# A change to a kernel

A Trainium2 kernel in raw Bass. Each change is traced through the code before it is run; then its result is given, and at the end why.

## The inputs

From the reference program:

~~~python
kernel_name = 'mk_vit_tower_cls_d1_tok_img512_r4_7e84dc'
~~~

The reference program's inputs, by name, type and shape:

~~~text
x: float32 [16, 96, 96, 3]
cls_tok: float32 [1, 1, 128]
L0_tok_conv_w: float32 [16, 16, 15, 128]
L0_tok_conv_b: float32 [128]
L0_tok_gamma: float32 [128]
L0_tok_beta: float32 [128]
L0_tok_dense_w: float32 [128, 128]
L0_tok_dense_b: float32 [128]
L0_attn_Wqkv: float32 [384, 128]
L0_attn_gamma: float32 [384]
L0_attn_beta: float32 [384]
L0_attn_Wproj: float32 [128, 128]
L0_attn_bproj: float32 [128]
L0_ffn_router_w: float32 [128, 8]
L0_ffn_w1: float32 [8, 128, 512]
L0_ffn_b1: float32 [8, 512]
L0_ffn_w2: float32 [8, 512, 128]
L0_ffn_b2: float32 [8, 128]
L0_ffn_gamma: float32 [8, 128]
L0_ffn_beta: float32 [8, 128]
~~~

## The kernel

This version passes the check below. Parts that the changes do not touch are left out, as marked.

~~~python
from contextlib import ExitStack
import numpy as np
import concourse.bass as bass
from concourse import mybir
F32 = mybir.dt.float32
BF16 = mybir.dt.bfloat16
F32R = mybir.dt.float32r
ALU = mybir.AluOpType
ACT = mybir.ActivationFunctionType
AX = mybir.AxisListType
B, IMG, CH, PATCH, D = 16, 96, 3, 16, 128
SIDE = IMG // PATCH
NP = SIDE * SIDE
NT = NP + 1
TOK = B * NT
PTOK = B * NP
TILES = -(-TOK // 128)
PAD = TILES * 128
HEADS, HD = 8, 16
E, F = 8, 512
FT = F // 128
BANK = 512
CUTS = ((0, BANK), (BANK, TOK))
PCUTS = ((0, BANK), (BANK, PTOK))
XROW = (IMG + 2) * CH
RNE = float(2 ** 23)
TIE = float(2 ** -22)
CAP = 4.0
V_B1, V_B2, V_CONVB, V_TG, V_TB, V_DENSEB, V_AG, V_AB, V_BPROJ, V_CLS, NV = 0, 32, 40, 41, 42, 43, 44, 47, 50, 51, 52
C_ID, C_CENTRE, C_NOT_LAST, C_NOT_FIRST, C_EVEN, C_ODD, C_RANK, C_TOP, C_BOTTOM, C_EPS, C_KEEP, CN = \
    0, 128, 256, 257, 258, 259, 260, 268, 269, 270, 273, 275
EPS = (1e-3, 1e-5, 1e-6)
# ... lines 33 to 49 left out
    def __init__(self, eng, sem):
        self.eng, self.sem, self.n = eng, sem, 0
    def mark(self, ins):
        self.n += 1
        ins.then_inc(self.sem, 1)
    def wait(self):
        self.eng.wait_ge(self.sem, self.n)
    def then(self, ins):
        self.mark(ins)
        self.wait()
def vit_layer(nc, consts, x, cls_tok, conv_w, conv_b, tok_g, tok_b, dense_w, dense_b, wqkv, attn_g, attn_b,
              wproj, bproj, router_w, w1, b1, w2, b2, ffn_g, ffn_b, out):
    with ExitStack() as ctx:
        def sb(name, shape, dt=F32):
            return ctx.enter_context(nc.sbuf_tensor(name, shape, dt))
        def sem(name):
            return ctx.enter_context(nc.semaphore(name))
        cst = sb("cst", [128, CN])
        ident = cst[:, C_ID:C_ID + 128]
        centre = cst[:, C_CENTRE:C_CENTRE + 128]
        evens = cst[:, C_KEEP:C_KEEP + 2]
        identb = sb("identb", [128, 128], BF16)
        ones = sb("ones", [128, 1])
        twos = sb("twos", [128, 128])
        vec = sb("vec", [64, 128])
        vecT = sb("vecT", [128, NV])
        vecC = sb("vecC", [128, NV])
        dw = sb("dw", [128, D])
        dwg = sb("dwg", [128, 2, D])
        c0 = sb("c0", [128, 2])
# ... lines 80 to 90 left out
        H = sb("H", [128, B, NT])
        Hc = sb("Hc", [128, B, NT])
        wt = sb("wt", [128, 4, D])
        wtT = sb("wtT", [128, 5, D])
# ... lines 95 to 105 left out
        A = sb("A", [128, 4, B // 2, 2 * NT], BF16)
# ... lines 107 to 109 left out
        rw = sb("rw", [128, E])
        L = sb("L", [128, TILES, E])
# ... lines 112 to 126 left out
        with ExitStack() as scope:
            def room(name, shape, dt=F32):
                return scope.enter_context(nc.sbuf_tensor(name, shape, dt))
# ... lines 130 to 132 left out
            XT = room("XT", [128, 8, PTOK])
# ... lines 134 to 145 left out
        with ExitStack() as scope:
            pre = scope.enter_context(nc.sbuf_tensor("pre", [128, 3, TOK], F32))
            pre2 = scope.enter_context(nc.sbuf_tensor("pre2", [128, 3, TOK], F32))
            spk = scope.enter_context(nc.sbuf_tensor("spk", [128, TOK], F32))
            spk2 = scope.enter_context(nc.sbuf_tensor("spk2", [128, TOK], F32))
            av0 = scope.enter_context(nc.sbuf_tensor("av0", [128, 4, 4, NT], F32))
            av = scope.enter_context(nc.sbuf_tensor("av", [128, B, NT], F32))
        hs = sb("hs", [128, 2, FT, TOK], F32R)
        X3p = sb("X3p", [128, 2, TOK], F32R)
        PS = ctx.enter_context(nc.psum_tensor("PS", [128, 8, BANK], F32))
        def wide(bank, cols):
            return PS[:, bank:bank + 2, :].rearrange("p b n -> p (b n)")[:, 0:cols]
        def halves(bank):
            return PS[:, bank:bank + 2, 0:TOK // 2]
        def in_halves(row):
            return row.rearrange("p (h n) -> p h n", h=2)
        def tile5(bank, t, rows=128):
            return PS[0:rows, bank + t // 4, (t % 4) * 128:(t % 4) * 128 + 128]
        s_cst, s_x, s_vec = sem("s_cst"), [sem("s_x0"), sem("s_x1")], sem("s_vec")
        s_halo_rows = sem("s_halo_rows")
        s_w = [sem(f"s_shift{i}") for i in range(5)]
        s_whalo, s_wt, s_dw, s_rw, s_w1, s_w2, s_gb = (sem(n) for n in
                                                      ("s_whalo", "s_wt", "s_dw", "s_rw", "s_w1", "s_w2", "s_gb"))
        pads = sem("pads")
        wpads = sem("wpads")
        tails = sem("tails")
        halo_ok = sem("halo_ok")
        px_act, px_dve = sem("px_act"), sem("px_dve")
        xt_ps, xt_act, xt_dve = sem("xt_ps"), sem("xt_act"), sem("xt_dve")
        small_ps, small_sb = sem("small_ps"), sem("small_sb")
        wk_ok, conv_ps, y_ok, sq_ok = sem("wk_ok"), sem("conv_ps"), sem("y_ok"), sem("sq_ok")
        dense_ok = sem("dense_ok")
# ... lines 178 to 195 left out
        dve_own, pool_own, act_own = sem("dve_own"), sem("pool_own"), sem("act_own")
        def gather(copy, k):
            m, c = k // 3, k % 3
            pix = xin[:, 1 + 8 * m:9 + 8 * m, CH:CH + IMG * CH].rearrange("p r (j w c) -> p j r w c", w=PATCH, c=CH)
            return copy(own_px[:, k, :, :].rearrange("p j (r w) -> p j r w", w=PATCH), pix[:, :, :, :, c])
        block = ctx.enter_context(nc.Block())
        @block.sync
        def _(sp):
            bands = x.rearrange("b (i r) w c -> (b i) r (w c)", r=PATCH)
            for m in range(2):
                nc.sync.dma_start(xin[:, 1 + 8 * m:9 + 8 * m, CH:CH + IMG * CH],
                                  bands[:, 8 * m:8 * m + 8, :]).then_inc(s_x[m], 16)
            nc.sync.dma_start(cst[:, :], consts).then_inc(s_cst, 16)
            sp.wait_ge(pads, 2)
            nc.sync.dma_start(xin[1:96, 0, CH:CH + IMG * CH], bands[0:95, PATCH - 1, :]).then_inc(s_halo_rows, 16)
            nc.sync.dma_start(xin[0:95, PATCH + 1, CH:CH + IMG * CH], bands[1:96, 0, :]).then_inc(s_halo_rows, 16)
            wq = conv_w.rearrange("i j c d -> (i j) (c d)")
            sp.wait_ge(wpads, 4)
            for s, step in ((0, 0), (1, 1), (2, -1), (3, PATCH), (4, -PATCH)):
                cols = slice(3 * s * D, (3 * s + 3) * D)
                if step == 0:
                    nc.sync.dma_start(wsh[:, 0, :, :], wq[:, cols].rearrange("(m q) n -> q m n", m=2)).then_inc(s_w[s], 16)
                    continue
                for m in range(2):
                    lo, hi = max(0, 128 * m + step), min(256, 128 * m + 128 + step)
                    nc.sync.dma_start(wsh[lo - step - 128 * m:hi - step - 128 * m, s, m, :],
                                      wq[lo:hi, cols]).then_inc(s_w[s], 16)
            nc.sync.dma_start(wt[:, 0:3, :], wqkv.rearrange("(k p) c -> p k c", p=128)).then_inc(s_wt, 16)
            nc.sync.dma_start(wt[:, 3, :], wproj).then_inc(s_wt, 16)
            nc.sync.dma_start(dw[:, :], dense_w).then_inc(s_dw, 16)
            nc.sync.dma_start(rw[:, :], router_w).then_inc(s_rw, 16)
            sides = (conv_w[:, 0, 3:6, :], conv_w[:, PATCH - 1, 6:9, :], conv_w[0, :, 9:12, :], conv_w[PATCH - 1, :, 12:15, :])
            for s, w in enumerate(sides):
                nc.sync.dma_start(wk[16 * s:16 * s + 16, 6:8, :], w[:, 0:3:2, :]).then_inc(s_whalo, 16)
                nc.sync.dma_start(wk[64 + 16 * s:80 + 16 * s, 6, :], w[:, 1, :]).then_inc(s_whalo, 16)
            nc.sync.dma_start(gbc[:, :, :].rearrange("p e d -> p (e d)"),
                              ffn_g.rearrange("e d -> (e d)").partition_broadcast(128)).then_inc(s_gb, 16)
            nc.sync.dma_start(fb[:, :], ffn_b).then_inc(s_gb, 16)
            for half in range(2):
                if half:
                    sp.wait_ge(w1_low, E // 2)
                    sp.wait_ge(w2_cen, E // 2)
                else:
                    sp.wait_ge(xt_ps, 16)
                four = slice(half * E // 2, (half + 1) * E // 2)
                nc.sync.dma_start(raw[:, 1, :, :].rearrange("p e (f d) -> p e f d", d=D),
                                  w2[four].rearrange("e (f p) d -> p e f d", p=128)).then_inc(s_w2, 16)
                nc.sync.dma_start(raw[:, 0, :, :], w1[four].rearrange("e p f -> p e f")).then_inc(s_w1, 16)
            def fill(e, slot):
                one = e if isinstance(e, int) else bass.ds(e, 1)
                src = parts[:, e, :, :] if isinstance(e, int) else parts[:, bass.ds(e, 1), :, :].rearrange("p o k f -> p (o k) f")
                nc.sync.dma_start(slot_w[:, slot, 0:2, :].bitcast(F32), src[:, 0:2, :].bitcast(F32)).then_inc(w1_slot[slot], 16)
                nc.sync.dma_start(slot_w[:, slot, 2:4, :].bitcast(F32), src[:, 2:4, :].bitcast(F32)).then_inc(w2_slot[slot], 16)
                nc.sync.dma_start(b1s[:, slot, :], vecT[:, bass.ds(e * FT + V_B1, FT)]).then_inc(b1_slot[slot], 16)
# ... lines 250 to 264 left out
            for t in range(TILES):
                sp.wait_ge(out_ok, t + 1)
                n = min(128, TOK - 128 * t)
                nc.sync.dma_start(rows[128 * t:128 * t + n, :], acc[0:n, t, :]).then_inc(s_out, 16)
            sp.wait_ge(s_out, 16 * TILES)
        @block.gpsimd
        def _(pool):
            for row, v in ((V_B1, b1.rearrange("e (f p) -> (e f) p", p=128)), (V_B2, b2),
                           (V_CONVB, conv_b.rearrange("(a d) -> a d", a=1)), (V_TG, tok_g.rearrange("(a d) -> a d", a=1)),
                           (V_TB, tok_b.rearrange("(a d) -> a d", a=1)), (V_DENSEB, dense_b.rearrange("(a d) -> a d", a=1)),
                           (V_AG, attn_g.rearrange("(k d) -> k d", d=D)), (V_AB, attn_b.rearrange("(k d) -> k d", d=D)),
                           (V_BPROJ, bproj.rearrange("(a d) -> a d", a=1)), (V_CLS, cls_tok.rearrange("a b d -> (a b) d"))):
                nc.gpsimd.dma_start(vec[row:row + v.shape[0], :], v).then_inc(s_vec, 16)
            xw = xin[:, :, :].rearrange("p r (w c) -> p r w c", c=CH)
            pool.wait_ge(pads, 3)
            pool.wait_ge(s_cst, 16)
            pool.wait_ge(s_x[0], 16)
            pool.wait_ge(s_x[1], 16)
# ... lines 283 to 289 left out
            for side, row, mask in ((2, 0, C_TOP), (3, PATCH + 1, C_BOTTOM)):
                for c in range(CH):
                    nc.gpsimd.tensor_scalar(
                        halo[:, :, c, side, :],
                        xw[:, row, 1:IMG + 1, c].rearrange("p (j w) -> p j w", w=PATCH),
                        cst[0:96, mask:mask + 1], None, ALU.mult).then_inc(halo_ok, 1)
            pool.wait_ge(small_sb, 2)
            pool.wait_ge(tails, 8)
            nc.gpsimd.tensor_scalar(H[:, :, 0], sq[:, 0:B], 0.0, vecT[:, V_CLS:V_CLS + 1], ALU.mult, ALU.add).then_inc(h_ok, 1)
            nc.gpsimd.tensor_scalar(Hc[:, :, 0], sq[:, 0:B], 0.0, vecC[:, V_CLS:V_CLS + 1], ALU.mult, ALU.add).then_inc(h_ok, 1)
            left = wtT[:, :, :]
            for part in range(2):
# ... lines 302 to 321 left out
            def low(e, f, begin=False):
                pool.wait_ge(hi_ok, e * FT + (f + 1))
                if not begin:
                    pool.wait_ge(mm2_done, e * FT + (f + 1 - FT))
                nc.gpsimd.tensor_tensor(hs[:, 1, f, :], rel[:, f % 2, :], hs[:, 0, f, :].bitcast(F32),
                                        ALU.subtract).then_inc(lo_pool, 1)
            def add(e):
                pool.wait_ge(z_ok, e + 2)
                gamma = gbc[:, e:e + 1, :] if isinstance(e, int) else gbc[:, bass.ds(e, 1), :]
                nc.gpsimd.tensor_tensor(zg[:, :, :], z[:, :, :], gamma.to_broadcast([128, TILES, D]), ALU.mult).then_inc(zg_ok, 1)
                pool.wait_ge(zg_ok, e + 1)
                pool.wait_ge(acc_ok, e + 1)
                nc.gpsimd.tensor_tensor(acc[:, :, :], acc[:, :, :], zg[:, :, :], ALU.add).then_inc(acc_ok, 1)
            def window(e, begin=False, end=False):
                low(e, 3, begin)
                if not begin:
                    add(e - 1)
                if not end:
                    low(e + 1, 1)
# ... lines 341 to 347 left out
        @block.tensor
        def _(pe):
            pe.wait_ge(s_cst, 16)
            pe.wait_ge(s_vec, 160)
            nc.tensor.transpose(PS[:, 4, 0:NV], vec[0:NV, :], ident[0:NV, 0:NV]).then_inc(small_ps, 1)
            def turn(k, half):
                n = 2 * k + half
                if n >= 4:
                    pe.wait_ge(xt_act if half == 0 else xt_dve, n // 2 - 1)
                for j in range(3):
                    pj = 3 * half + j
                    if k < 6:
                        pix, rows = own_px[:, k, pj, :], 128
                    elif k == 6:
                        pix, rows = halo[:, pj, 0:2, :, :].rearrange("p c s i -> p (c s i)"), 128
                    else:
                        pix, rows = halo[:, pj, 2, :, :].rearrange("p s i -> p (s i)"), 64
                    mm = nc.tensor.transpose(PS[0:rows, n % 4, 96 * j:96 * j + 96], pix, ident[0:96, 0:96])
                mm.then_inc(xt_ps, 1)
            for k in range(6):
                pe.wait_ge(px_act if k % 3 == 0 else px_dve, 1 + k // 3 if k % 3 == 0 else k - k // 3)
                for half in range(2):
                    turn(k, half)
            pe.wait_ge(small_sb, 1)
            nc.tensor.matmul(PS[:, 4, 128:128 + NV], centre, vecT[:, :], start=True, stop=True).then_inc(small_ps, 1)
            pe.wait_ge(halo_ok, 12)
            for k in (6, 7):
                for half in range(2):
                    turn(k, half)
            for k in range(8):
                if k == 2:
                    pe.wait_ge(s_wt, 32)
                    for v in range(4):
                        mm = nc.tensor.transpose(PS[:, 5, 128 * v:128 * v + 128], wt[:, v, :], ident)
                    mm.then_inc(small_ps, 1)
                    pe.wait_ge(s_dw, 16)
                    pe.wait_ge(small_sb, 2)
                    nc.tensor.matmul(PS[:, 4, 200:201], dw[:, :], vecT[:, V_TB:V_TB + 1], start=True, stop=True).then_inc(small_ps, 1)
                    pe.wait_ge(small_sb, 4)
                    nc.tensor.matmul(PS[:, 4, 202:203], centre, c0[:, 0:1], start=True, stop=True).then_inc(small_ps, 1)
                pe.wait_ge(wk_ok, k + 1)
                pe.wait_ge(xt_act, k + 1)
                pe.wait_ge(xt_dve, k + 1)
                rows = 128 if k < 7 else 64
                for n, (a, b) in enumerate(PCUTS):
                    mm = nc.tensor.matmul(PS[:, 6 + n, 0:b - a], wkc[0:rows, k, :], XT[0:rows, k, a:b],
                                          start=(k == 0), stop=(k == 7))
            mm.then_inc(conv_ps, 1)
            def squares(n, bank):
                pe.wait_ge(sq_ok, n)
                for t in range(TILES):
                    mm = nc.tensor.matmul(PS[:, bank, t:t + 1], sq[:, 128 * t:128 * t + 128], ones[:, :], start=True, stop=True)
                mm.then_inc(var_ps, 1)
            def spread(n, bank):
                for t in range(TILES):
                    pe.wait_ge(diag_ok, TILES * (n - 1) + t + 1)
                    mm = nc.tensor.matmul(tile5(bank, t), twos[:, :], diag[:, t, :], start=True, stop=True)
                mm.then_inc(bc_ps, 1)
# ... lines 406 to 408 left out
                for n, (a, b) in enumerate(PCUTS):
                    mm = nc.tensor.matmul(PS[:, 2 * v + n, 0:b - a], dwg[:, v, :], ysb[:, a:b], start=True, stop=True)
                mm.then_inc(t_ps, 1)
            squares(1, 6)
            pe.wait_ge(small_sb, 5)
            spread(1, 4)
            squares(2, 6)
# ... lines 416 to 424 left out
            def scores(rnd, banks):
                for p in range(4):
                    pr = 4 * rnd + p
                    for half in range(2):
                        col = NT * (2 * pr + half)
                        for hp in range(4):
                            mm = nc.tensor.matmul(
                                PS[64 * half:64 * half + 64, banks[hp], 2 * NT * p:2 * NT * p + 2 * NT],
                                kvs[32 * hp:32 * hp + 32, 0, col:col + 64], qe[32 * hp:32 * hp + 32, :, col:col + NT],
                                start=True, stop=True)
                mm.then_inc(sc_ps, 1)
# ... lines 436 to 480 left out
            def exact(bank, w, x, start, stop):
                for k, (i, j) in enumerate(((0, 0), (0, 1), (1, 0))):
                    for n in range(2):
                        mm = nc.tensor.matmul(PS[:, bank + n, 0:TOK // 2], w[i], x[j][:, n * TOK // 2:(n + 1) * TOK // 2],
                                              start=start and k == 0, stop=stop and k == 2)
                return mm
            def first(slot, f):
                exact(2 * (f % 2), [slot_w[:, slot, k, 128 * f:128 * f + 128] for k in (0, 1)],
                      [X3p[:, k, :] for k in (0, 1)], True, True).then_inc(g_ps, 1)
            def second(slot, f):
                exact(4, [slot_w[:, slot, k, 128 * f:128 * f + 128] for k in (2, 3)],
                      [hs[:, k, f, :] for k in (0, 1)], f == 0, f == FT - 1).then_inc(mm2_done, 1)
            def turn_back():
                for t in range(TILES):
                    mm = nc.tensor.transpose(tile5(6, t), ysum[:, 128 * t:128 * t + 128], ident)
                mm.then_inc(turn_ps, 1)
# ... lines 497 to 540 left out
            mm.then_inc(beta_ps, 1)
        @block.scalar
        def _(act):
            for m in range(2):
                act.wait_ge(s_x[m], 16)
                gather(nc.scalar.copy, 3 * m).then_inc(px_act, 1)
            act.wait_ge(small_ps, 1)
            nc.scalar.copy(vecT[:, :], PS[:, 4, 0:NV]).then_inc(small_sb, 1)
            def evacuate(k):
                rows = 128 if k < 7 else 64
                act.wait_ge(xt_ps, 2 * k + 1)
                nc.scalar.copy(
                    XT[0:rows, k, :].rearrange("p (q j) -> p j q", j=SIDE)[:, 0:3, :],
                    PS[0:rows, 2 * k % 4, 0:288].rearrange("p (j q) -> p j q", j=3)).then_inc(xt_act, 1)
            for k in range(6):
                evacuate(k)
            act.wait_ge(small_ps, 2)
            nc.scalar.copy(vecC[:, :], PS[:, 4, 128:128 + NV]).then_inc(small_sb, 1)
            evacuate(6)
            evacuate(7)
            act.wait_ge(small_ps, 3)
            nc.scalar.copy(wtT[:, 0:4, :], PS[:, 5, :].rearrange("p (k c) -> p k c", k=4)).then_inc(small_sb, 1)
            act.wait_ge(small_ps, 4)
            nc.scalar.activation(c0[:, 0:1], PS[:, 4, 200:201], ACT.Identity,
                                 bias=vecT[:, V_DENSEB:V_DENSEB + 1]).then_inc(small_sb, 1)
            act.wait_ge(small_ps, 5)
            nc.scalar.copy(c0[:, 1:2], PS[:, 4, 202:203]).then_inc(small_sb, 1)
            act.wait_ge(wcen_ok, 1)
            nc.scalar.copy(wpart[:, 0, :, :], wtT[:, :, :]).then_inc(wpart_ok, 1)
            for part in (1, 2):
                act.wait_ge(wrem_ok, part)
                nc.scalar.copy(wpart[:, part, :, :], wrem[:, part - 1, :, :]).then_inc(wpart_ok, 1)
            def high(e):
                at = e % (E // 2)
                act.wait_ge(s_w1, 16 * (e // 4 + 1))
                act.wait_ge(conv_ps, 1)
                nc.scalar.copy(parts[:, e, 0, :], raw[:, 0, at, :]).then_inc(w1_high, 1)
                act.wait_ge(w2_cen, e + 1)
                nc.scalar.copy(parts[:, e, 2, :], cen[:, e % 2, :]).then_inc(w2_high, 1)
# ... lines 580 to 584 left out
            def root(n):
                act.wait_ge(v_ok, n)
                nc.scalar.activation(r_s[:, :], r_v[:, :], ACT.Sqrt).then_inc(root_ok, 1)
            act.wait_ge(t_ps, 1)
            nc.scalar.copy(h0[:, 0, :], wide(0, PTOK)).then_inc(t_sb, 1)
            root(1)
            act.wait_ge(t_ps, 2)
            nc.scalar.copy(h0[:, 1, :], wide(2, PTOK)).then_inc(t_sb, 1)
            act.wait_ge(h0_ok, 1)
            nc.scalar.activation(Hc[:, :, 1:NT], h1[:, :].rearrange("p (b n) -> p b n", b=B), ACT.Identity,
                                 bias=c0[:, 1:2]).then_inc(h_ok, 1)
            act.wait_ge(h_ok, 3)
            nc.scalar.activation(sq[:, 0:TOK], Hc[:, :, :].rearrange("p b n -> p (b n)"), ACT.Square).then_inc(sq_ok, 1)
# ... lines 598 to 622 left out
            def relu(e, slot, f, pair, begin=False):
                act.wait_ge(g_ps, e * FT + (f + 1))
                if f == 0:
                    act.wait_ge(b1_slot[slot], pair * 16 + 16)
                if not begin:
                    act.wait_ge(hi_ok, e * FT + (f - 1))
                    act.wait_ge(lo_pool if f % 2 else lo_dve, e * 2 + f // 2)
                nc.scalar.activation(in_halves(rel[:, f % 2, :]), halves(2 * (f % 2)), ACT.Relu, bias=b1s[:, slot, f:f + 1]).then_inc(relu_ok, 1)
            def statistics(e):
                act.wait_ge(turn_ps, e + 1)
                for t in range(TILES):
                    nc.scalar.activation(junk[:, t, :], tile5(6, t), ACT.Square,
                                         accum_out=ssq[:, t:t + 1]).then_inc(ssq_ok, 1)
                act.wait_ge(ssq_ok, e * TILES + TILES)
                nc.scalar.activation(f_s[:, 0, :], ssq[:, :], ACT.Sqrt, scale=1.0 / D,
                                     bias=cst[:, C_EPS + 2:C_EPS + 3]).then_inc(froot, 1)
            def scale(e):
                act.wait_ge(ffac, e + 1)
                act.wait_ge(acc_ok, e + 1)
                for t in range(TILES):
                    zt = nc.scalar.activation(z[:, t, :], tile5(6, t), ACT.Copy, scale=frw[:, t:t + 1])
                zt.then_inc(z_ok, 1)
            def window(pair, slot, begin=False, end=False):
                e = pair * 2 + slot
                relu(e, slot, 2, pair)
                if not begin:
                    statistics(e - 1)
                relu(e, slot, 3, pair)
                if not end:
                    relu(e + 1, 1 - slot, 0, pair + slot)
                if not begin:
                    scale(e - 1)
                if not end:
                    relu(e + 1, 1 - slot, 1, pair + slot)
# ... lines 657 to 672 left out
        def _(dve):
            own = Steps(dve, dve_own)
            for row in (0, PATCH + 1):
                nc.vector.memset(xin[:, row, :], 0.0).then_inc(pads, 1)
            nc.vector.memset(xin[:, 1:PATCH + 1, :].rearrange("p r (w c) -> p r w c", c=CH)[:, :, 0:IMG + 2:IMG + 1, :],
                             0.0).then_inc(pads, 1)
            for s, rows, m in ((1, slice(96, 128), 1), (2, slice(0, 32), 0), (3, slice(96, 128), 1), (4, slice(0, 32), 0)):
                nc.vector.memset(wsh[rows, s, m, :], 0.0).then_inc(wpads, 1)
            for tile_, val in ((ones[:, :], 1.0), (twos[:, :], 2.0), (sq[:, :], 1.0), (kvs[:, :, TOK:PAD], 0.0),
                               (X3[:, TOK:PAD], 0.0), (ysum[:, TOK:PAD], 0.0), (acc[:, TILES - 1, :], 0.0)):
                nc.vector.memset(tile_, val).then_inc(tails, 1)
            dve.wait_ge(s_cst, 16)
            nc.vector.tensor_copy(identb[:, :], ident).then_inc(tails, 1)
            for m in range(2):
                dve.wait_ge(s_x[m], 16)
                for c in (1, 2):
                    gather(nc.vector.tensor_copy, 3 * m + c).then_inc(px_dve, 1)
            def evacuate(k):
                rows = 128 if k < 7 else 64
                dve.wait_ge(xt_ps, 2 * k + 2)
                nc.vector.tensor_copy(
                    XT[0:rows, k, :].rearrange("p (q j) -> p j q", j=SIDE)[:, 3:6, :],
                    PS[0:rows, (2 * k + 1) % 4, 0:288].rearrange("p (j q) -> p j q", j=3)).then_inc(xt_dve, 1)
            for k in range(6):
                evacuate(k)
            flat = [wk[:, 3 * m:3 * m + 3, :].rearrange("p c d -> p (c d)") for m in range(2)]
            dve.wait_ge(s_w[0], 16)
            for s in range(1, 5):
                dve.wait_ge(s_w[s], 32)
                for m in range(2):
                    before = wsh[:, 0, m, :] if s == 1 else flat[m]
                    if s > 1:
                        dve.wait_ge(dve_own, own.n - 1)
                    if s < 3:
                        mask = cst[:, C_NOT_LAST:C_NOT_LAST + 1] if s == 1 else cst[:, C_NOT_FIRST:C_NOT_FIRST + 1]
                        own.mark(nc.vector.scalar_tensor_tensor(flat[m], wsh[:, s, m, :], mask, before, ALU.mult, ALU.add))
                    else:
                        own.mark(nc.vector.tensor_tensor(flat[m], wsh[:, s, m, :], before, ALU.add))
            for lo, hi, rows in ((0, 3, 128), (3, 6, 128), (6, 7, 128), (7, 8, 64)):
                if lo == 6:
                    dve.wait_ge(s_whalo, 128)
                own.wait()
                own.then(nc.vector.tensor_reduce(mean8[0:rows, lo:hi], wk[0:rows, lo:hi, :], AX.X, ALU.add))
                own.then(nc.vector.tensor_scalar(nmean8[0:rows, lo:hi], mean8[0:rows, lo:hi], 1.0 / D, None, ALU.mult))
                nc.vector.tensor_tensor(wkc[0:rows, lo:hi, :], wk[0:rows, lo:hi, :],
                                        nmean8[0:rows, lo:hi].unsqueeze(2).to_broadcast([rows, hi - lo, D]),
                                        ALU.subtract).then_inc(wk_ok, hi - lo)
                if hi == 6:
                    for k in (6, 7):
                        evacuate(k)
            dve.wait_ge(s_dw, 16)
            dve.wait_ge(small_sb, 1)
            own.then(nc.vector.tensor_scalar(dwg[:, 0, :], dw[:, :], vecT[:, V_TG:V_TG + 1], None, ALU.mult))
            own.then(nc.vector.tensor_reduce(mean8[:, 0:1], dwg[:, 0, :], AX.X, ALU.add))
            own.then(nc.vector.tensor_scalar(nmean8[:, 0:1], mean8[:, 0:1], 1.0 / D, None, ALU.mult))
            nc.vector.tensor_scalar(dwg[:, 1, :], dwg[:, 0, :], nmean8[:, 0:1], None, ALU.subtract).then_inc(dense_ok, 2)
            dve.wait_ge(small_sb, 3)
            own.then(nc.vector.tensor_reduce(mean8[:, 1:2], wtT[:, 3, :], AX.X, ALU.add))
            own.then(nc.vector.tensor_scalar(nmean8[:, 1:2], mean8[:, 1:2], 1.0 / D, None, ALU.mult))
            nc.vector.tensor_scalar(wtT[:, 4, :], wtT[:, 3, :], nmean8[:, 1:2], None, ALU.subtract).then_inc(wcen_ok, 1)
            def row_means(e):
                dve.wait_ge(s_w2, 16 * (e // 4 + 1))
                own.then(nc.vector.tensor_reduce(w2s[:, e, :], raw[:, 1, e % (E // 2), :].rearrange("p (f d) -> p f d", d=D),
                                                 AX.X, ALU.add))
                nc.vector.tensor_scalar(w2m[:, e, :], w2s[:, e, :], 1.0 / D, None, ALU.mult).then_inc(w2m_ok, 1)
            for e in range(E // 2):
                row_means(e)
            def factor(n, bank):
                dve.wait_ge(var_ps, n)
                nc.vector.tensor_scalar(r_v[:, :], PS[:, bank, 0:TILES], 1.0 / D, EPS[n - 1], ALU.mult, ALU.add).then_inc(v_ok, 1)
                dve.wait_ge(root_ok, n)
                own.then(nc.vector.reciprocal(r_a[:, :], r_s[:, :]))
                own.then(nc.vector.tensor_tensor(r_b[:, :], r_v[:, :], r_a[:, :], ALU.mult))
                own.then(nc.vector.tensor_tensor(r_c[:, :], r_b[:, :], r_s[:, :], ALU.add))
                own.then(nc.vector.reciprocal(r_h[:, :], r_c[:, :]))
                for t in range(TILES):
                    nc.vector.tensor_scalar(diag[:, t, :], ident, r_h[:, t:t + 1], None, ALU.mult).then_inc(diag_ok, 1)
# ... lines 750 to 823 left out
            def bc(col):
                return col.unsqueeze(2).to_broadcast([128, TILES, E])
# ... lines 826 to 829 left out
            def best(level, values, top, pick):
                own.then(nc.vector.tensor_reduce(top, values, AX.X, ALU.max))
                own.then(nc.vector.tensor_tensor(g[0][:, :, :], values, bc(top), ALU.is_equal))
                own.then(nc.vector.tensor_tensor(g[1][:, :, :], g[0][:, :, :], rank, ALU.mult))
                own.then(nc.vector.tensor_reduce(gs[:, 5, :], g[1][:, :, :], AX.X, ALU.max))
                own.then(nc.vector.tensor_tensor(pick, g[1][:, :, :], bc(gs[:, 5, :]), ALU.is_equal))
# ... lines 836 to 839 left out
            def close_sum(e):
                dve.wait_ge(mm2_done, e * FT + FT)
                if not (isinstance(e, int) and e == 0):
                    dve.wait_ge(turn_ps, e)
                bias = vecC[:, V_B2 + e:V_B2 + e + 1] if isinstance(e, int) else vecC[:, bass.ds(e + V_B2, 1)]
                nc.vector.scalar_tensor_tensor(in_halves(ysum[:, 0:TOK]), halves(4), bias, in_halves(X3[:, 0:TOK]), ALU.add,
                                               ALU.add).then_inc(ysum_ok, 1)
            def split(e, f, begin=False):
                dve.wait_ge(relu_ok, e * FT + (f + 1))
                if not begin:
                    dve.wait_ge(mm2_done, e * FT + (f + 1 - FT))
                nc.vector.tensor_copy(hs[:, 0, f, :], rel[:, f % 2, :]).then_inc(hi_ok, 1)
                if f % 2 == 0:
                    dve.wait_ge(hi_ok, e * FT + (f + 1))
                    nc.vector.tensor_tensor(hs[:, 1, f, :], rel[:, f % 2, :], hs[:, 0, f, :].bitcast(F32),
                                            ALU.subtract).then_inc(lo_dve, 1)
# ... lines 856 to 871 left out
            def window(e, end=False):
                close_sum(e - 1)
                split(e, 2)
                split(e, 3)
                finish(e - 1)
                if not end:
                    split(e + 1, 0)
                    split(e + 1, 1)
# ... lines 880 to 911 left out
_INS = ['x', 'cls_tok', 'L0_tok_conv_w', 'L0_tok_conv_b', 'L0_tok_gamma', 'L0_tok_beta', 'L0_tok_dense_w',
        'L0_tok_dense_b', 'L0_attn_Wqkv', 'L0_attn_gamma', 'L0_attn_beta', 'L0_attn_Wproj', 'L0_attn_bproj',
        'L0_ffn_router_w', 'L0_ffn_w1', 'L0_ffn_b1', 'L0_ffn_w2', 'L0_ffn_b2', 'L0_ffn_gamma', 'L0_ffn_beta']
def kernel(**inputs):
    import concourse.bacc as _bacc
    from concourse.bass_utils import run_bass_kernel_spmd as _run
    nc = _bacc.Bacc("TRN2", target_bir_lowering=False, num_devices=1)
    arrays = {"consts_dram": constants()}
    for name in _INS:
        arrays[f"in_{name}_dram"] = np.ascontiguousarray(inputs[name])
    args = [nc.dram_tensor(n, a.shape, F32, kind="ExternalInput").ap() for n, a in arrays.items()]
    out = nc.dram_tensor("out_dram", (B, NT, D), F32, kind="ExternalOutput").ap()
    vit_layer(nc, *args, out)
    r = _run(nc, [arrays], core_ids=[0])
    return r.results[0]["out_dram"]
~~~

## The check

Each version is built for the chip and then run in the instruction-level simulator with its race detector on. The run must end, and the outputs must be finite and agree with the reference within bounds. A version can fail by a data race, a semaphore race, a deadlock, NaN or inf, wrong values, a read of memory that it has not written, or a refusal by the build. The simulator fills memory that was never written with NaN and refuses most reads of bytes that still belong to an earlier tile.

## Change 1, to the kernel above

~~~diff
--- before.py
+++ after.py
@@ -163,7 +163,7 @@
             return PS[0:rows, bank + t // 4, (t % 4) * 128:(t % 4) * 128 + 128]
         s_cst, s_x, s_vec = sem("s_cst"), [sem("s_x0"), sem("s_x1")], sem("s_vec")
         s_halo_rows = sem("s_halo_rows")
-        s_w = [sem(f"s_shift{i}") for i in range(5)]
+        s_w = [[sem(f"s_shift{i}_half{m}") for i in range(5)] for m in range(2)]
         s_whalo, s_wt, s_dw, s_rw, s_w1, s_w2, s_gb = (sem(n) for n in
                                                       ("s_whalo", "s_wt", "s_dw", "s_rw", "s_w1", "s_w2", "s_gb"))
         pads = sem("pads")
@@ -171,7 +171,7 @@
         tails = sem("tails")
         halo_ok = sem("halo_ok")
         px_act, px_dve = sem("px_act"), sem("px_dve")
-        xt_ps, xt_act, xt_dve = sem("xt_ps"), sem("xt_act"), sem("xt_dve")
+        xt_ps, xt_sb = sem("xt_ps"), sem("xt_sb")
         small_ps, small_sb = sem("small_ps"), sem("small_sb")
         wk_ok, conv_ps, y_ok, sq_ok = sem("wk_ok"), sem("conv_ps"), sem("y_ok"), sem("sq_ok")
         dense_ok = sem("dense_ok")
@@ -205,29 +205,32 @@
             for m in range(2):
                 nc.sync.dma_start(xin[:, 1 + 8 * m:9 + 8 * m, CH:CH + IMG * CH],
                                   bands[:, 8 * m:8 * m + 8, :]).then_inc(s_x[m], 16)
-            nc.sync.dma_start(cst[:, :], consts).then_inc(s_cst, 16)
+                if m == 0:
+                    nc.sync.dma_start(cst[:, :], consts).then_inc(s_cst, 16)
             sp.wait_ge(pads, 2)
             nc.sync.dma_start(xin[1:96, 0, CH:CH + IMG * CH], bands[0:95, PATCH - 1, :]).then_inc(s_halo_rows, 16)
             nc.sync.dma_start(xin[0:95, PATCH + 1, CH:CH + IMG * CH], bands[1:96, 0, :]).then_inc(s_halo_rows, 16)
             wq = conv_w.rearrange("i j c d -> (i j) (c d)")
             sp.wait_ge(wpads, 4)
-            for s, step in ((0, 0), (1, 1), (2, -1), (3, PATCH), (4, -PATCH)):
-                cols = slice(3 * s * D, (3 * s + 3) * D)
-                if step == 0:
-                    nc.sync.dma_start(wsh[:, 0, :, :], wq[:, cols].rearrange("(m q) n -> q m n", m=2)).then_inc(s_w[s], 16)
-                    continue
-                for m in range(2):
+            for m in range(2):
+                for s, step in ((0, 0), (1, 1), (2, -1), (3, PATCH), (4, -PATCH)):
                     lo, hi = max(0, 128 * m + step), min(256, 128 * m + 128 + step)
                     nc.sync.dma_start(wsh[lo - step - 128 * m:hi - step - 128 * m, s, m, :],
-                                      wq[lo:hi, cols]).then_inc(s_w[s], 16)
+                                      wq[lo:hi, 3 * s * D:(3 * s + 3) * D]).then_inc(s_w[m][s], 16)
             nc.sync.dma_start(wt[:, 0:3, :], wqkv.rearrange("(k p) c -> p k c", p=128)).then_inc(s_wt, 16)
             nc.sync.dma_start(wt[:, 3, :], wproj).then_inc(s_wt, 16)
-            nc.sync.dma_start(dw[:, :], dense_w).then_inc(s_dw, 16)
-            nc.sync.dma_start(rw[:, :], router_w).then_inc(s_rw, 16)
             sides = (conv_w[:, 0, 3:6, :], conv_w[:, PATCH - 1, 6:9, :], conv_w[0, :, 9:12, :], conv_w[PATCH - 1, :, 12:15, :])
             for s, w in enumerate(sides):
                 nc.sync.dma_start(wk[16 * s:16 * s + 16, 6:8, :], w[:, 0:3:2, :]).then_inc(s_whalo, 16)
                 nc.sync.dma_start(wk[64 + 16 * s:80 + 16 * s, 6, :], w[:, 1, :]).then_inc(s_whalo, 16)
+            nc.sync.dma_start(dw[:, :], dense_w).then_inc(s_dw, 16)
+            for row, v in ((V_B1, b1.rearrange("e (f p) -> (e f) p", p=128)), (V_B2, b2),
+                           (V_CONVB, conv_b.rearrange("(a d) -> a d", a=1)), (V_TG, tok_g.rearrange("(a d) -> a d", a=1)),
+                           (V_TB, tok_b.rearrange("(a d) -> a d", a=1)), (V_DENSEB, dense_b.rearrange("(a d) -> a d", a=1)),
+                           (V_AG, attn_g.rearrange("(k d) -> k d", d=D)), (V_AB, attn_b.rearrange("(k d) -> k d", d=D)),
+                           (V_BPROJ, bproj.rearrange("(a d) -> a d", a=1)), (V_CLS, cls_tok.rearrange("a b d -> (a b) d"))):
+                nc.sync.dma_start(vec[row:row + v.shape[0], :], v).then_inc(s_vec, 16)
+            nc.sync.dma_start(rw[:, :], router_w).then_inc(s_rw, 16)
             nc.sync.dma_start(gbc[:, :, :].rearrange("p e d -> p (e d)"),
                               ffn_g.rearrange("e d -> (e d)").partition_broadcast(128)).then_inc(s_gb, 16)
             nc.sync.dma_start(fb[:, :], ffn_b).then_inc(s_gb, 16)
@@ -236,7 +239,7 @@
                     sp.wait_ge(w1_low, E // 2)
                     sp.wait_ge(w2_cen, E // 2)
                 else:
-                    sp.wait_ge(xt_ps, 16)
+                    sp.wait_ge(xt_ps, 8)
                 four = slice(half * E // 2, (half + 1) * E // 2)
                 nc.sync.dma_start(raw[:, 1, :, :].rearrange("p e (f d) -> p e f d", d=D),
                                   w2[four].rearrange("e (f p) d -> p e f d", p=128)).then_inc(s_w2, 16)
@@ -269,12 +272,8 @@
             sp.wait_ge(s_out, 16 * TILES)
         @block.gpsimd
         def _(pool):
-            for row, v in ((V_B1, b1.rearrange("e (f p) -> (e f) p", p=128)), (V_B2, b2),
-                           (V_CONVB, conv_b.rearrange("(a d) -> a d", a=1)), (V_TG, tok_g.rearrange("(a d) -> a d", a=1)),
-                           (V_TB, tok_b.rearrange("(a d) -> a d", a=1)), (V_DENSEB, dense_b.rearrange("(a d) -> a d", a=1)),
-                           (V_AG, attn_g.rearrange("(k d) -> k d", d=D)), (V_AB, attn_b.rearrange("(k d) -> k d", d=D)),
-                           (V_BPROJ, bproj.rearrange("(a d) -> a d", a=1)), (V_CLS, cls_tok.rearrange("a b d -> (a b) d"))):
-                nc.gpsimd.dma_start(vec[row:row + v.shape[0], :], v).then_inc(s_vec, 16)
+            for s, rows, m in ((2, slice(0, 32), 0), (4, slice(0, 32), 0), (1, slice(96, 128), 1), (3, slice(96, 128), 1)):
+                nc.gpsimd.memset(wsh[rows, s, m, :], 0.0).then_inc(wpads, 1)
             xw = xin[:, :, :].rearrange("p r (w c) -> p r w c", c=CH)
             pool.wait_ge(pads, 3)
             pool.wait_ge(s_cst, 16)
@@ -348,51 +347,47 @@
         @block.tensor
         def _(pe):
             pe.wait_ge(s_cst, 16)
-            pe.wait_ge(s_vec, 160)
-            nc.tensor.transpose(PS[:, 4, 0:NV], vec[0:NV, :], ident[0:NV, 0:NV]).then_inc(small_ps, 1)
-            def turn(k, half):
-                n = 2 * k + half
-                if n >= 4:
-                    pe.wait_ge(xt_act if half == 0 else xt_dve, n // 2 - 1)
-                for j in range(3):
-                    pj = 3 * half + j
+            def turn(k):
+                if k >= 2:
+                    pe.wait_ge(xt_sb, k - 1)
+                for j in range(SIDE):
                     if k < 6:
-                        pix, rows = own_px[:, k, pj, :], 128
+                        pix, rows = own_px[:, k, j, :], 128
                     elif k == 6:
-                        pix, rows = halo[:, pj, 0:2, :, :].rearrange("p c s i -> p (c s i)"), 128
+                        pix, rows = halo[:, j, 0:2, :, :].rearrange("p c s i -> p (c s i)"), 128
                     else:
-                        pix, rows = halo[:, pj, 2, :, :].rearrange("p s i -> p (s i)"), 64
-                    mm = nc.tensor.transpose(PS[0:rows, n % 4, 96 * j:96 * j + 96], pix, ident[0:96, 0:96])
+                        pix, rows = halo[:, j, 2, :, :].rearrange("p s i -> p (s i)"), 64
+                    mm = nc.tensor.transpose(PS[0:rows, 2 * (k % 2) + j // 3, 96 * (j % 3):96 * (j % 3) + 96], pix,
+                                             ident[0:96, 0:96])
                 mm.then_inc(xt_ps, 1)
             for k in range(6):
-                pe.wait_ge(px_act if k % 3 == 0 else px_dve, 1 + k // 3 if k % 3 == 0 else k - k // 3)
-                for half in range(2):
-                    turn(k, half)
-            pe.wait_ge(small_sb, 1)
-            nc.tensor.matmul(PS[:, 4, 128:128 + NV], centre, vecT[:, :], start=True, stop=True).then_inc(small_ps, 1)
-            pe.wait_ge(halo_ok, 12)
-            for k in (6, 7):
-                for half in range(2):
-                    turn(k, half)
+                pe.wait_ge(px_dve if k % 3 == 2 else px_act, 1 + k // 3 if k % 3 == 2 else 2 * (k // 3) + k % 3 + 1)
+                turn(k)
             for k in range(8):
-                if k == 2:
+                if k == 3:
+                    pe.wait_ge(halo_ok, 12)
+                    turn(6)
+                    turn(7)
+                if k == 5:
                     pe.wait_ge(s_wt, 32)
                     for v in range(4):
                         mm = nc.tensor.transpose(PS[:, 5, 128 * v:128 * v + 128], wt[:, v, :], ident)
                     mm.then_inc(small_ps, 1)
-                    pe.wait_ge(s_dw, 16)
+                    pe.wait_ge(s_vec, 160)
+                    nc.tensor.transpose(PS[:, 4, 0:NV], vec[0:NV, :], ident[0:NV, 0:NV]).then_inc(small_ps, 1)
+                if k == 7:
                     pe.wait_ge(small_sb, 2)
-                    nc.tensor.matmul(PS[:, 4, 200:201], dw[:, :], vecT[:, V_TB:V_TB + 1], start=True, stop=True).then_inc(small_ps, 1)
-                    pe.wait_ge(small_sb, 4)
-                    nc.tensor.matmul(PS[:, 4, 202:203], centre, c0[:, 0:1], start=True, stop=True).then_inc(small_ps, 1)
+                    nc.tensor.matmul(PS[:, 4, 128:128 + NV], centre, vecT[:, :], start=True, stop=True).then_inc(small_ps, 1)
                 pe.wait_ge(wk_ok, k + 1)
-                pe.wait_ge(xt_act, k + 1)
-                pe.wait_ge(xt_dve, k + 1)
+                pe.wait_ge(xt_sb, k + 1)
                 rows = 128 if k < 7 else 64
                 for n, (a, b) in enumerate(PCUTS):
                     mm = nc.tensor.matmul(PS[:, 6 + n, 0:b - a], wkc[0:rows, k, :], XT[0:rows, k, a:b],
                                           start=(k == 0), stop=(k == 7))
             mm.then_inc(conv_ps, 1)
+            pe.wait_ge(s_dw, 16)
+            pe.wait_ge(small_sb, 3)
+            nc.tensor.matmul(PS[:, 4, 200:201], dw[:, :], vecT[:, V_TB:V_TB + 1], start=True, stop=True).then_inc(small_ps, 1)
             def squares(n, bank):
                 pe.wait_ge(sq_ok, n)
                 for t in range(TILES):
@@ -409,6 +404,8 @@
                 for n, (a, b) in enumerate(PCUTS):
                     mm = nc.tensor.matmul(PS[:, 2 * v + n, 0:b - a], dwg[:, v, :], ysb[:, a:b], start=True, stop=True)
                 mm.then_inc(t_ps, 1)
+            pe.wait_ge(small_sb, 4)
+            nc.tensor.matmul(PS[:, 4, 202:203], centre, c0[:, 0:1], start=True, stop=True).then_inc(small_ps, 1)
             squares(1, 6)
             pe.wait_ge(small_sb, 5)
             spread(1, 4)
@@ -541,30 +538,29 @@
             mm.then_inc(beta_ps, 1)
         @block.scalar
         def _(act):
-            for m in range(2):
+            def own_pixels(m):
                 act.wait_ge(s_x[m], 16)
-                gather(nc.scalar.copy, 3 * m).then_inc(px_act, 1)
-            act.wait_ge(small_ps, 1)
-            nc.scalar.copy(vecT[:, :], PS[:, 4, 0:NV]).then_inc(small_sb, 1)
+                for c in (0, 1):
+                    gather(nc.scalar.copy, 3 * m + c).then_inc(px_act, 1)
             def evacuate(k):
                 rows = 128 if k < 7 else 64
-                act.wait_ge(xt_ps, 2 * k + 1)
+                act.wait_ge(xt_ps, k + 1)
+                at = 2 * (k % 2)
                 nc.scalar.copy(
-                    XT[0:rows, k, :].rearrange("p (q j) -> p j q", j=SIDE)[:, 0:3, :],
-                    PS[0:rows, 2 * k % 4, 0:288].rearrange("p (j q) -> p j q", j=3)).then_inc(xt_act, 1)
-            for k in range(6):
+                    XT[0:rows, k, :].rearrange("p (q b j) -> p b j q", j=3, b=2),
+                    PS[0:rows, at:at + 2, 0:288].rearrange("p b (j q) -> p b j q", j=3)).then_inc(xt_sb, 1)
+            own_pixels(0)
+            evacuate(0)
+            evacuate(1)
+            own_pixels(1)
+            for k in range(2, 8):
                 evacuate(k)
+            act.wait_ge(small_ps, 1)
+            nc.scalar.copy(wtT[:, 0:4, :], PS[:, 5, :].rearrange("p (k c) -> p k c", k=4)).then_inc(small_sb, 1)
             act.wait_ge(small_ps, 2)
+            nc.scalar.copy(vecT[:, :], PS[:, 4, 0:NV]).then_inc(small_sb, 1)
+            act.wait_ge(small_ps, 3)
             nc.scalar.copy(vecC[:, :], PS[:, 4, 128:128 + NV]).then_inc(small_sb, 1)
-            evacuate(6)
-            evacuate(7)
-            act.wait_ge(small_ps, 3)
-            nc.scalar.copy(wtT[:, 0:4, :], PS[:, 5, :].rearrange("p (k c) -> p k c", k=4)).then_inc(small_sb, 1)
-            act.wait_ge(small_ps, 4)
-            nc.scalar.activation(c0[:, 0:1], PS[:, 4, 200:201], ACT.Identity,
-                                 bias=vecT[:, V_DENSEB:V_DENSEB + 1]).then_inc(small_sb, 1)
-            act.wait_ge(small_ps, 5)
-            nc.scalar.copy(c0[:, 1:2], PS[:, 4, 202:203]).then_inc(small_sb, 1)
             act.wait_ge(wcen_ok, 1)
             nc.scalar.copy(wpart[:, 0, :, :], wtT[:, :, :]).then_inc(wpart_ok, 1)
             for part in (1, 2):
@@ -585,11 +581,16 @@
             def root(n):
                 act.wait_ge(v_ok, n)
                 nc.scalar.activation(r_s[:, :], r_v[:, :], ACT.Sqrt).then_inc(root_ok, 1)
+            act.wait_ge(small_ps, 4)
+            nc.scalar.activation(c0[:, 0:1], PS[:, 4, 200:201], ACT.Identity,
+                                 bias=vecT[:, V_DENSEB:V_DENSEB + 1]).then_inc(small_sb, 1)
             act.wait_ge(t_ps, 1)
             nc.scalar.copy(h0[:, 0, :], wide(0, PTOK)).then_inc(t_sb, 1)
             root(1)
             act.wait_ge(t_ps, 2)
             nc.scalar.copy(h0[:, 1, :], wide(2, PTOK)).then_inc(t_sb, 1)
+            act.wait_ge(small_ps, 5)
+            nc.scalar.copy(c0[:, 1:2], PS[:, 4, 202:203]).then_inc(small_sb, 1)
             act.wait_ge(h0_ok, 1)
             nc.scalar.activation(Hc[:, :, 1:NT], h1[:, :].rearrange("p (b n) -> p b n", b=B), ACT.Identity,
                                  bias=c0[:, 1:2]).then_inc(h_ok, 1)
@@ -676,57 +677,44 @@
                 nc.vector.memset(xin[:, row, :], 0.0).then_inc(pads, 1)
             nc.vector.memset(xin[:, 1:PATCH + 1, :].rearrange("p r (w c) -> p r w c", c=CH)[:, :, 0:IMG + 2:IMG + 1, :],
                              0.0).then_inc(pads, 1)
-            for s, rows, m in ((1, slice(96, 128), 1), (2, slice(0, 32), 0), (3, slice(96, 128), 1), (4, slice(0, 32), 0)):
-                nc.vector.memset(wsh[rows, s, m, :], 0.0).then_inc(wpads, 1)
             for tile_, val in ((ones[:, :], 1.0), (twos[:, :], 2.0), (sq[:, :], 1.0), (kvs[:, :, TOK:PAD], 0.0),
                                (X3[:, TOK:PAD], 0.0), (ysum[:, TOK:PAD], 0.0), (acc[:, TILES - 1, :], 0.0)):
                 nc.vector.memset(tile_, val).then_inc(tails, 1)
-            dve.wait_ge(s_cst, 16)
-            nc.vector.tensor_copy(identb[:, :], ident).then_inc(tails, 1)
-            for m in range(2):
+            def own_pixels(m):
                 dve.wait_ge(s_x[m], 16)
-                for c in (1, 2):
-                    gather(nc.vector.tensor_copy, 3 * m + c).then_inc(px_dve, 1)
-            def evacuate(k):
-                rows = 128 if k < 7 else 64
-                dve.wait_ge(xt_ps, 2 * k + 2)
-                nc.vector.tensor_copy(
-                    XT[0:rows, k, :].rearrange("p (q j) -> p j q", j=SIDE)[:, 3:6, :],
-                    PS[0:rows, (2 * k + 1) % 4, 0:288].rearrange("p (j q) -> p j q", j=3)).then_inc(xt_dve, 1)
-            for k in range(6):
-                evacuate(k)
-            flat = [wk[:, 3 * m:3 * m + 3, :].rearrange("p c d -> p (c d)") for m in range(2)]
-            dve.wait_ge(s_w[0], 16)
-            for s in range(1, 5):
-                dve.wait_ge(s_w[s], 32)
-                for m in range(2):
-                    before = wsh[:, 0, m, :] if s == 1 else flat[m]
-                    if s > 1:
-                        dve.wait_ge(dve_own, own.n - 1)
-                    if s < 3:
-                        mask = cst[:, C_NOT_LAST:C_NOT_LAST + 1] if s == 1 else cst[:, C_NOT_FIRST:C_NOT_FIRST + 1]
-                        own.mark(nc.vector.scalar_tensor_tensor(flat[m], wsh[:, s, m, :], mask, before, ALU.mult, ALU.add))
-                    else:
-                        own.mark(nc.vector.tensor_tensor(flat[m], wsh[:, s, m, :], before, ALU.add))
-            for lo, hi, rows in ((0, 3, 128), (3, 6, 128), (6, 7, 128), (7, 8, 64)):
-                if lo == 6:
-                    dve.wait_ge(s_whalo, 128)
-                own.wait()
+                gather(nc.vector.tensor_copy, 3 * m + 2).then_inc(px_dve, 1)
+            def centred(lo, hi, rows):
                 own.then(nc.vector.tensor_reduce(mean8[0:rows, lo:hi], wk[0:rows, lo:hi, :], AX.X, ALU.add))
                 own.then(nc.vector.tensor_scalar(nmean8[0:rows, lo:hi], mean8[0:rows, lo:hi], 1.0 / D, None, ALU.mult))
                 nc.vector.tensor_tensor(wkc[0:rows, lo:hi, :], wk[0:rows, lo:hi, :],
                                         nmean8[0:rows, lo:hi].unsqueeze(2).to_broadcast([rows, hi - lo, D]),
                                         ALU.subtract).then_inc(wk_ok, hi - lo)
-                if hi == 6:
-                    for k in (6, 7):
-                        evacuate(k)
+            own_pixels(0)
+            own_pixels(1)
+            dve.wait_ge(s_cst, 16)
+            for m in range(2):
+                flat = wk[:, 3 * m:3 * m + 3, :].rearrange("p c d -> p (c d)")
+                dve.wait_ge(s_w[m][0], 16)
+                for s in range(1, 5):
+                    dve.wait_ge(s_w[m][s], 16)
+                    if s < 3:
+                        mask = cst[:, C_NOT_LAST:C_NOT_LAST + 1] if s == 1 else cst[:, C_NOT_FIRST:C_NOT_FIRST + 1]
+                        own.then(nc.vector.scalar_tensor_tensor(flat, wsh[:, s, m, :], mask,
+                                                                wsh[:, 0, m, :] if s == 1 else flat, ALU.mult, ALU.add))
+                    else:
+                        own.then(nc.vector.tensor_tensor(flat, wsh[:, s, m, :], flat, ALU.add))
+                centred(3 * m, 3 * m + 3, 128)
+            dve.wait_ge(s_whalo, 128)
+            centred(6, 7, 128)
+            centred(7, 8, 64)
+            nc.vector.tensor_copy(identb[:, :], ident).then_inc(tails, 1)
             dve.wait_ge(s_dw, 16)
-            dve.wait_ge(small_sb, 1)
+            dve.wait_ge(small_sb, 2)
             own.then(nc.vector.tensor_scalar(dwg[:, 0, :], dw[:, :], vecT[:, V_TG:V_TG + 1], None, ALU.mult))
             own.then(nc.vector.tensor_reduce(mean8[:, 0:1], dwg[:, 0, :], AX.X, ALU.add))
             own.then(nc.vector.tensor_scalar(nmean8[:, 0:1], mean8[:, 0:1], 1.0 / D, None, ALU.mult))
             nc.vector.tensor_scalar(dwg[:, 1, :], dwg[:, 0, :], nmean8[:, 0:1], None, ALU.subtract).then_inc(dense_ok, 2)
-            dve.wait_ge(small_sb, 3)
+            dve.wait_ge(small_sb, 1)
             own.then(nc.vector.tensor_reduce(mean8[:, 1:2], wtT[:, 3, :], AX.X, ALU.add))
             own.then(nc.vector.tensor_scalar(nmean8[:, 1:2], mean8[:, 1:2], 1.0 / D, None, ALU.mult))
             nc.vector.tensor_scalar(wtT[:, 4, :], wtT[:, 3, :], nmean8[:, 1:2], None, ALU.subtract).then_inc(wcen_ok, 1)
~~~

### Trace

1. Hunks in order.
 - `s_w` becomes two lists, per half and shift. `xt_act` and `xt_dve` merge into `xt_sb`.
 - sync: `consts` goes between the two pixel loads. `wsh` loads go half by half. `vec` loads move here from Pool. `dw`, `rw` come later. The `raw` wait becomes `xt_ps` 8.
 - Pool: four `wsh` memsets replace the `vec` loads.
 - PE: `turn(k)` covers six groups in two banks. The vec, `wt` and `centre` work moves to k = 5 and 7, and the `c0` matmuls move after the convolution.
 - ACT: takes two gathers per half and all evacuations. The order of `small_sb` increments changes.
 - DVE: one gather per half, weight chain per half, `identb` late, two `small_sb` waits renumbered.

2. `wsh` loads. m=0: step 0 gives lo 0, hi 128. Step 1 gives 1..129 into rows 0:128. Step -1 gives 0..127 into rows 1:128. Step 16 gives 16..144 into 0:128. Step -16 gives 0..112 into 16:128. m=1: step 1 gives 129..256 into 0:127; step 16 gives 144..256 into 0:112; steps -1 and -16 fill all 128 rows. The missing rows are 127 and 112:128 for (1,1), (3,1), and 0 and 0:16 for (2,0), (4,0). The Pool memsets cover exactly those four pairs.

3. Can a load overtake a memset, or DVE read a zero row unordered? sync does `sp.wait_ge(wpads, 4)`, and Pool alone makes four increments. DVE then waits `s_w[m][s]` at 16, fed by one DMA each. The chain Pool, sync, DMA, DVE closes it. The memsets stand first on Pool, before any wait.

4. Pixel counts. ACT increments `px_act` for k = 0, 1, 3, 4 as 1, 2, 3, 4; PE waits 2*(k//3)+k%3+1 = 1, 2, 3, 4. DVE gives `px_dve` 1 and 2 for k = 2 and 5; PE waits 1 and 2. They match.

5. Banks of `turn`. k=0 writes banks 0 and 1, k=1 banks 2 and 3; k=2 waits `xt_sb` 1, meaning `evacuate(0)` has read banks 0 and 1. k=7 waits 6, meaning `evacuate(5)`. ACT completes in order, and `xt_ps` k+1 is carried by the last transpose. The convolution accumulates in banks 6 and 7, so its accumulation is untouched by these transposes.

6. Evacuation view. Old target was q*6 + 3*half + j. New `"p (q b j) -> p b j q"` with b=2, j=3 gives q*6 + 3b + j, and the source is `PS[0:rows, at:at+2, 0:288]` as b, j, q. 96*6 = 576 = PTOK. Three free dimensions each side, on an engine that reads PSUM: legal. Values agree.

7. Is there a cycle among ACT, PE and DVE? ACT does pixels 0, evacuations 0 and 1, pixels 1, evacuations 2..7. PE reaches `turn(5)` with those and DVE's two pixel gathers, then conv k = 0..2 needs `wk_ok` 3, which DVE gives without waiting on PE. At k=3 PE waits `halo_ok` 12 from Pool, whose printed waits before that are `pads`, pixels and constants (lines 283 to 289 are left out). Then `turn(6)` and `turn(7)` need `xt_sb` 5 and 6. No cycle appears.

8. `raw` load at `xt_ps` 8: eight increments now exist, the last after `turn(7)`, so all eight sets of pixel transposes have been made, the same point as 16 before. What `raw` overlays is left out. The `vec` DMAs precede that wait on sync, so they are not held by it.

9. DVE chain. Each shift uses `own.then`, so the in-place update is waited for. `centred(6, 7, 128)` follows `s_whalo` 128 = eight DMAs. `wk_ok` climbs 3, 6, 7, 8, which suits PE's k+1.

10. `small_ps` and `small_sb`, run by hand. PE k=5: `wt` transposes, `small_ps` 1; vec transpose, 2. ACT: `wtT` copy gives `small_sb` 1; `vecT` copy gives 2. PE k=7 waits `small_sb` 2, does `centre` into bank 4, `small_ps` 3. ACT copies `vecC`, `small_sb` 3. PE then waits 3 for column 200, `small_ps` 4; ACT `c0[:, 0:1]`, 4; PE waits 4 for column 202, `small_ps` 5; ACT `c0[:, 1:2]`, 5. Bank 4 alternates properly, and ACT's `small_ps` 4 wait comes before `root(1)`, so no lock arises from the printed lines.

11. Old numbering was 1 `vecT`, 2 `vecC`, 3 `wtT`. New numbering is 1 `wtT`, 2 `vecT`, 3 `vecC`. Who reads under the old numbers? DVE: `dwg` from `vecT` now waits 2, and `wtT` waits 1. Both updated.

12. Pool: `pool.wait_ge(small_sb, 2)` and `pool.wait_ge(tails, 8)`, in lines that the diff does not touch. Then `H[:, :, 0]` uses `vecT`, covered by 2. Next `Hc[:, :, 0]` uses `vecC[:, V_CLS:V_CLS + 1]`. Does 2 imply that `vecC` is written? No: the copy into `vecC` is the third increment, and it needs a PE matmul that itself starts only after `small_sb` 2.

13. Does another wait order it? The eighth `tails` increment is the `identb` copy, which now follows `centred(7, 8, 64)`; DVE has no `small_sb` wait before it. `halo_ok` and the pixel waits concern earlier work. Between the `H` and `Hc` instructions there is no wait. The engines are unsynchronised except by semaphores, as the Trainium skill says in its architecture page. So Pool's read and ACT's write of `vecC` are unordered.

14. What happens in time? Suppose `small_sb` 2 is the later of Pool's two waits. Pool then needs only the 16-column `H` operation before reading, while PE must run a matmul and ACT a copy. The read would likely come first and take unwritten NaN bytes into `Hc`. If `tails` 8 is later, the copy may already have landed, yet the pair remains unordered. The fault as a pair of accesses holds on every schedule; the NaN only on some.

15. Hidden readers of `vecC` (the y stage, later Pool lines) cannot be judged. Steps 2 to 10 give no other fault. Ranking: the unordered `vecC` access, certain by the semaphores, comes first; NaN or an unwritten read is its timing-dependent form. The forecast is a data race on `vecC` between Pool and ACT.

Verdict before the run: it fails with a data race (chance of passing: 4 in 100).

### Result

The version read memory that it had not written, or went out of bounds.

~~~text
RuntimeError: Attempt to read data for sbuf tensor vecC (id: 12) accessed memory that's uninitialized
~~~

## Trying a fix

Steps 12 to 14 found it: the uninitialised `vecC` is Pool's `Hc` operand, admitted by `pool.wait_ge(small_sb, 2)`. Pool must wait for 3. DVE likewise lost its wait for 3, and a left-out reader likely relied on it; a wait before `wcen_ok` covers DVE and ACT.

~~~diff
--- before.py
+++ after.py
@@ -293,5 +293,5 @@
                         xw[:, row, 1:IMG + 1, c].rearrange("p (j w) -> p j w", w=PATCH),
                         cst[0:96, mask:mask + 1], None, ALU.mult).then_inc(halo_ok, 1)
-            pool.wait_ge(small_sb, 2)
+            pool.wait_ge(small_sb, 3)
             pool.wait_ge(tails, 8)
             nc.gpsimd.tensor_scalar(H[:, :, 0], sq[:, 0:B], 0.0, vecT[:, V_CLS:V_CLS + 1], ALU.mult, ALU.add).then_inc(h_ok, 1)
@@ -718,4 +718,5 @@
             own.then(nc.vector.tensor_reduce(mean8[:, 1:2], wtT[:, 3, :], AX.X, ALU.add))
             own.then(nc.vector.tensor_scalar(nmean8[:, 1:2], mean8[:, 1:2], 1.0 / D, None, ALU.mult))
+            dve.wait_ge(small_sb, 3)
             nc.vector.tensor_scalar(wtT[:, 4, :], wtT[:, 3, :], nmean8[:, 1:2], None, ALU.subtract).then_inc(wcen_ok, 1)
             def row_means(e):
~~~

The third `small_sb` increment is carried by the `vecC` copy, and the first two come earlier on ACT, so both vectors are written before Pool reads. That copy needs `halo_ok`, `wk_ok` 7 and the PE matmul, all supplied before the new waits, and ACT makes it before it waits for `wcen_ok`; no cycle arises. What remains is a hidden reader of a renumbered count, or an overlay in left-out lines. Chance of passing: 86 in 100.

The patched version passed the check.

The run confirms that the two waits together satisfy the check; it was not run on a chip. Raising Pool's wait orders the unordered read that the printed lines show. The message names `vecC` but no engine, so that the refused read was Pool's is inferred from those lines; a reader in left-out lines could also have raised it. The added `dve.wait_ge(small_sb, 3)` rests on a guess at left-out lines. It is more order than the printed lines need: the `wcen_ok` subtraction can no longer come before the `vecC` copy, though ACT waits for `wcen_ok` only after issuing that copy.

## Why change 1 failed

The deciding rule is in the code's counts, with the Trainium skill's architecture page: engines synchronise only through semaphores. Before the change ACT's second increment of `small_sb` was carried by the `vecC` copy itself, so Pool's wait for 2 covered both vectors. A chip would be exposed too: an early read puts stale bytes into `Hc`, from which ACT computes squares over every column.

The trace in hindsight. Steps 11 to 13 reached the cause. The error is in steps 14 and 15: step 15 ranked the race first and called the unwritten read its "timing-dependent form", so the verdict named the wrong way of failing. Step 14 had already followed the order to the read of unwritten bytes: from `small_sb` 2, Pool has one 16-column operation ahead of the read, while the write needs a matmul and then a copy. `vecC` has no earlier printed writer, so an early read meets unwritten memory, and the check has its own way of failing for that.

Whether `tails` 8 or `small_sb` 2 came last was left open in step 14. DVE's `identb` copy comes before DVE's first wait on `small_sb` and, in the printed lines, waits on neither PE nor ACT, which made an early `tails` plausible, though not certain. The result shows that a read came before the write.

Step 14 also said that NaN would enter `Hc`; the read was refused before that.

To carry over. When a change reorders the increments of a shared counting semaphore, recount every wait on it on every engine, including lines that the diff leaves alone. Where the unordered read is of an SBUF buffer's first write, by an elementwise instruction like Pool's `tensor_scalar` here, and the reader has the shorter path, forecast an unwritten read rather than a race report.
